# A change to a kernel

A Trainium2 kernel in raw Bass. Each change is traced through the code before it is run; then its result is given, and at the end why.

## The inputs

From the reference program:

~~~python
kernel_name = 'mk_recurrent_d2_jaxref_r4_be57a7'
~~~

The reference program's inputs, by name, type and shape:

~~~text
L0_attn_x: float32 [2, 2048, 256]
L0_attn_Wq: float32 [256, 256]
L0_attn_Wk: float32 [256, 256]
L0_attn_Wv: float32 [256, 256]
L0_attn_Wo: float32 [256, 256]
L0_ffn_router_w: float32 [256, 8]
L0_ffn_w1: float32 [8, 256, 1024]
L0_ffn_w2: float32 [8, 1024, 256]
L1_attn_W_qkv: float32 [256, 3072]
L1_attn_W_out: float32 [1024, 256]
L1_ffn_Wr: float32 [8, 256]
L1_ffn_We: float32 [8, 256, 256]
~~~

## The kernel

This version passes the check below. Parts that the changes do not touch are left out, as marked.

~~~python
from contextlib import ExitStack
import concourse.bass as bass
from concourse import mybir
F32 = mybir.dt.float32
BF16 = mybir.dt.bfloat16
F32R = mybir.dt.float32r
U32 = mybir.dt.uint32
I32 = mybir.dt.int32
ALU = mybir.AluOpType
ACT = mybir.ActivationFunctionType
X = mybir.AxisListType.X
P = 128
B, S, D = 2, 2048, 256
T = B * S
NT = T // P
CH = 512
TC = CH // P
# ... lines 18 to 22 left out
NEG = -1e30
HD = D // H
# ... lines 25 to 28 left out
GH = 4
HG = H // GH
KT = S // P
QC = S // CH
QR = 3 * HD
MR = QR + 2
HALF = P // 2
PARTS = ((0, 0), (0, 1), (1, 0))
DH = 64
J = H * DH
CAP1 = int(S * 2 / E * 1.5) + 1
def wait(eng, sem, value):
    if isinstance(value, int) and value <= 0:
        return
    eng.wait_ge(sem, value)
# ... lines 44 to 49 left out
class Chain:
    def __init__(self, eng, sem):
        self.eng, self.sem, self.base, self.k = eng, sem, 0, 0
    def link(self, ins):
        self.k += 1
        ins.then_inc(self.sem, 1)
        self.eng.wait_ge(self.sem, self.base + self.k)
class Stage:
    def __init__(self, nc, ctx, prefix=""):
        self.nc, self.ctx, self.prefix = nc, ctx, prefix
    def sb(self, name, shape, dt=F32):
        return self.ctx.enter_context(self.nc.sbuf_tensor(self.prefix + name, shape, dt))
    def ps(self, name, shape, dt=F32):
        return self.ctx.enter_context(self.nc.psum_tensor(self.prefix + name, shape, dt))
    def sem(self, name):
        return self.ctx.enter_context(self.nc.semaphore(self.prefix + name))
def build_constants(nc, keep):
    with ExitStack() as ctx:
        st = Stage(nc, ctx, "c_")
# ... lines 69 to 71 left out
        def _(pool):
            ch = Chain(pool, pool_step)
            ch.link(pool.memset(keep["identity"][:, :], 0.0))
            ch.link(pool.affine_select(out=keep["identity"][:, :], in_=keep["identity"][:, :], compare_op=ALU.not_equal,
                                       fill=1.0, base=0, pattern=[[-1, P]], channel_multiplier=1))
            ch.link(pool.tensor_copy(keep["identity16"][:, :], keep["identity"][:, :]))
            ch.link(pool.memset(keep["ones16"][:, :], 1.0))
            ch.link(pool.affine_select(out=keep["before16"][:, :], in_=keep["ones16"][:, :], compare_op=ALU.is_gt,
                                       fill=0.0, base=0, pattern=[[1, P]], channel_multiplier=-1))
            ch.link(pool.memset(keep["zero16"][:, :], 0.0))
            ch.link(pool.iota(keep["expert"][:, :, :], pattern=[[1, E], [0, NT]], base=0, channel_multiplier=0,
                              allow_small_or_imprecise_dtypes=True))
            ch.link(pool.iota(keep["expert8"][:, :, :], pattern=[[1, E], [0, NT]], base=E, channel_multiplier=0,
                              allow_small_or_imprecise_dtypes=True))
            for half, low_base in ((0, -HALF), (1, 0)):
                for part, base in ((slice(0, P), low_base), (slice(0, HALF), HALF * half)):
                    ch.link(pool.memset(keep["turn_halves"][part, half, :], 0.0))
                    ch.link(pool.affine_select(out=keep["turn_halves"][part, half, :], in_=keep["turn_halves"][part, half, :],
                                               compare_op=ALU.not_equal, fill=1.0, base=base, pattern=[[-1, P]],
                                               channel_multiplier=1))
# ... lines 92 to 100 stand in the diff
                v = keep[name][:, :, :].rearrange("p e (b t) -> p (e b) t", t=span)
                ch.link(pool.memset(v[:, :, 0:1], 0.0))
def first_max(vec, ch, keep, logits, out_max, equal, first, onehot):
    ch.link(vec.tensor_reduce(out_max, logits.rearrange("p e t -> p t e"), X, ALU.max))
    ch.link(vec.tensor_tensor(equal, logits, out_max.unsqueeze(1).to_broadcast([P, E, NT]), ALU.is_equal))
    ch.link(vec.scalar_tensor_tensor(out=equal, in0=equal, scalar=-float(E), in1=keep["expert8"][:, :, :],
                                     op0=ALU.mult, op1=ALU.add))
    ch.link(vec.tensor_reduce(first, equal.rearrange("p e t -> p t e"), X, ALU.min))
    ch.link(vec.tensor_tensor(onehot, keep["expert"][:, :, :], first.unsqueeze(1).to_broadcast([P, E, NT]), ALU.is_equal))
def places(vec, ch, keep, running, tile_before, tile_total, total, scanned, place):
    flat = "p e t -> p (e t)"
    ch.link(vec.tensor_copy(total, tile_total.rearrange("p (e t) -> p e t", e=E)))
    ch.link(vec.tensor_tensor_scan(scanned.rearrange(flat), keep[running][:, :, :].rearrange(flat), total.rearrange(flat),
                                   0.0, ALU.mult, ALU.add))
    ch.link(vec.tensor_tensor(scanned, scanned, total, ALU.subtract))
    ch.link(vec.tensor_tensor(place, scanned, tile_before.rearrange("p (e t) -> p e t", e=E), ALU.add))
# ... lines 117 to 131 left out
def inverse_root(vec, ch, out, value, half):
    ch.link(vec.tensor_scalar(value, value, EPS, None, ALU.add))
    ch.link(vec.tensor_scalar(half.bitcast(I32), value.bitcast(I32), 1, None, ALU.logical_shift_right))
    ch.link(vec.tensor_scalar(out.bitcast(I32), half.bitcast(I32), -1.0, float(0x5F3759DF), ALU.mult, ALU.add))
    for _ in range(3):
        ch.link(vec.scalar_tensor_tensor(out=half, in0=out, scalar=-0.5, in1=out, op0=ALU.mult, op1=ALU.mult))
        ch.link(vec.tensor_tensor(half, half, value, ALU.mult))
        ch.link(vec.scalar_tensor_tensor(out=out, in0=half, scalar=1.5, in1=out, op0=ALU.add, op1=ALU.mult))
ROOT_STEPS = 12
NORM_STEPS = ROOT_STEPS + 3
def layer_norm(vec, ch, src, dst, stats, mv, var, half, rstd, spare, before_write):
    for t in range(TC):
        ins = vec.bn_stats(stats[:, t, :], src[:, t, :])
    ch.link(ins)
    vec.memset(spare, 0.0)
    for t in range(TC):
        ins = vec.bn_aggr(mv[:, t, :], stats[:, t, :])
    ch.link(ins)
    ch.link(vec.tensor_copy(var, mv[:, :, 1]))
    inverse_root(vec, ch, rstd, var, half)
    before_write()
    for t in range(TC):
        ins = vec.tensor_scalar(dst[:, t, :], src[:, t, :], mv[:, t, 0:1], rstd[:, t:t + 1], ALU.subtract, ALU.mult)
    return ins
def stage_project(nc, io, keep, dram):
    with ExitStack() as ctx:
        st = Stage(nc, ctx, "p_")
# ... lines 159 to 166 left out
        half = st.sb("half", [P, 2, TC])
# ... lines 168 to 172 left out
        spare = st.sb("spare", [P, 1])
# ... lines 174 to 210 left out
        def _(sp):
# ... lines 212 to 220 left out
            def load_again(c, u):
                at = snap(sp, c * CH)
# ... lines 223 to 225 left out
            def store(c, u):
                at = snap(sp, c * CH)
# ... lines 228 to 248 left out
        def _(vec):
            vec.memset(keep["zero"][:, :], 0.0)
            ch = Chain(vec, dve_step)
            def split_weights():
                vec.wait_ge(weights_landed, 64)
                for n, (hi, lo, src) in enumerate(((wqk_r[0][:, :, :, :], wqk_r[1][:, :, :, :], wqk[:, :, :, :]),
# ... lines 255 to 257 left out
                    low_part(vec, lo, src, hi).then_inc(weights_split, 1)
            def normalise(c, n, u):
# ... lines 260 to 264 left out
                layer_norm(vec, ch, xin[:, u, :, :], xn[:, u, :, :], stats[:, u, :, :], mv[:, u, :, :], var[:, u, :],
                           half[:, u, :], rstd[:, u, :], spare[:, :], before_write).then_inc(xn_ready, 1)
# ... lines 267 to 308 left out
        def _(act):
# ... lines 310 to 333 left out
            act.activation(expd[:, :, :], shifted[:, :, :], ACT.Exp).then_inc(exp_ready, 1)
# ... lines 335 to 367 left out
def attention_steps():
    maxima, ends = [], []
    for c in range(QC):
        for g in range(GH // 2):
# ... lines 372 to 379 left out
    whole = sum(cost(u) for u in maxima)
    lead, at = 0, 0
    while at < LEAD * whole:
        at += cost(maxima[lead])
        lead += 1
    def flow(lo, hi, dg):
        for n in range(lo, hi):
            yield ("A", dg, *maxima[n])
            if n + 1 in ends:
                c = ends.index(n + 1)
                yield ("M", dg, c)
                yield ("MT", dg, c)
    def weave(ahead):
        pairs = [(c, j) for c in range(QC) for j in range(TC * (c + 1))]
        total = sum(width(*p) for p in pairs) * GH // 2
        ahead, steps, done, ahead_done, late = list(ahead), [], 0, 0, []
        def advance():
            nonlocal ahead_done
            while ahead and ahead_done * total < done * whole:
                u = ahead.pop(0)
                if u[0] == "A":
                    ahead_done += cost(u[2:])
                if u[0] == "MT":
                    late.append([u, 3])
                else:
                    steps.append(u)
        for n, (c, j) in enumerate(pairs):
            for g in range(GH // 2):
                steps.append(("S", c, j, g))
# ... lines 409 to 412 left out
                while late and late[0][1] <= 0:
                    steps.append(late.pop(0)[0])
            if n:
                pc, pj = pairs[n - 1]
                steps.append(("PV", pc, pj))
                if pj == TC * (pc + 1) - 1:
                    steps.append(("COPY", pc))
                    late.append([("O", pc), 3])
        c, j = pairs[-1]
        steps += ahead + [u for u, _ in late] + [("PV", c, j), ("COPY", c), ("O", c)]
        return steps
# ... lines 424 to 437 stand in the diff
    n_loads = q_loads * QC + k_loads
    M = GH * TC
    M_LANDED = 4 * 16
    with ExitStack() as ctx:
        st = Stage(nc, ctx, "a_")
        qa = [st.sb(f"qa{u}", [P, QC, GH // 2, CH], F32R) for u in range(2)]
        kb = [st.sb(f"kb{u}", [P, GH // 2, S], F32R) for u in range(2)]
        vg = [st.sb(f"vg{u}", [P, KT, GH, 32]) for u in range(2)]
        probs = st.sb("probs", [P, 4, 2, CH])
        best = st.sb("best", [P, QC, 2, M // 2, QC])
        neg = st.sb("neg", [P, M])
# ... lines 449 to 458 stand in the diff
        v_loaded = [st.sem(f"v_loaded{u}") for u in range(2)]
# ... lines 460 to 465 stand in the diff
        o_stored = [st.sem(f"o_stored{c}") for c in range(2)]
        dve_step = st.sem("dve_step")
        cleared, scattered = st.sem("cleared"), st.sem("scattered")
        block = ctx.enter_context(nc.Block())
        def bank_of(u, r):
            assert 2 * n_ring % RING == 0
            return ring[(r_head + u * n_ring + r) % RING]
        def half(e, rows):
            return slice(HALF * e, HALF * e + rows)
        primed = 1
        def groups(eng):
            with eng.Fori(0, HG - 1) as i:
                for u in range(2):
                    yield 2 * i + u, i, u, steps
            for u in range(2):
                yield 2 * (HG - 1) + u, HG - 1, u, (steps, last_steps)[u]
        def load_q(eng, first, u, signals):
            for c in range(QC):
                for r, part in enumerate(parts_q):
                    rows = dram["qk_parts"][0, part, bass.ds(first, GH * HD), u * S + c * CH:u * S + (c + 1) * CH]
                    for e in range(2):
                        at = HALF * e + r * HD
                        eng.dma_start(qa[u][at:at + HD, c, :, :].bitcast(F32), rows.rearrange("(g e d) n -> e d g n", e=2, d=HD)[e]
                                      ).then_inc(signals[c], 16)
        def load_k(eng, first, u, signal):
            for r, part in enumerate(parts_k):
                rows = dram["qk_parts"][1, part, bass.ds(first, GH * HD), u * S:(u + 1) * S]
                for e in range(2):
                    at = HALF * e + r * HD
                    eng.dma_start(kb[u][at:at + HD, :, :].bitcast(F32), rows.rearrange("(g e d) n -> e d g n", e=2, d=HD)[e]
                                  ).then_inc(signal, 16)
# ... lines 497 to 502 stand in the diff
            table = dram["expert_in"].rearrange("(p a) d -> p (a d)", p=P)
            n = table.shape[1] // CH
            for k in range(n):
                pool.dma_start(table[:, k * CH:(k + 1) * CH], keep["zero"][:, :]).then_inc(cleared, 16)
            pool.wait_ge(cleared, 16 * n)
            for t in range(NT):
# ... lines 509 to 514 stand in the diff
            def load(first, u):
                load_q(sp, first, u, [loaded[u]] * QC)
                load_k(sp, first, u, loaded[u])
                load_v(first, u)
            def load_v(first, u):
                for h in range(GH):
                    sp.dma_start(vg[u][:, :, h, 0:HD],
                                 dram["v"][u * S:(u + 1) * S, bass.ds(first + h * HD, HD)]
                                 .rearrange("(j p) d -> p j d", p=P)).then_inc(v_loaded[u], 16)
            def store_rows(u, c, r):
                sp.wait_ge(ring_taken, r + 1)
                for part in range(2):
                    for e in range(2):
                        at, n = HALF * e + QR + part, part * M + e * M // 2
                        sp.dma_start(qa[u][at:at + 1, c, :, :].bitcast(F32).rearrange("o g (i q) -> o (g i) q", q=P),
                                     neg_rows[n:n + M // 2, c % 2, :].bitcast(F32)).then_inc(m_landed[c], 16)
            load_q(sp, 0, 0, first_q)
            for u in range(2):
                for e in range(2):
                    at = HALF * e + QR
# ... lines 535 to 591 stand in the diff
                next_seen = False
                for s in order:
                    if s[0] == "A":
# ... lines 595 to 602 stand in the diff
                        r += 1
# ... lines 604 to 636 stand in the diff
                    elif s[0] == "O":
                        c = s[1]
# ... lines 639 to 645 stand in the diff
        @block.scalar
        def _(act):
            def store(g, i, u, c, r):
                act.wait_ge(ring_taken, r_head + g * n_ring + r + 1)
                act.dma_start(dram["attn0"][u * S + c * CH:u * S + (c + 1) * CH, bass.ds(i * GH * HD, GH * HD)]
                              .rearrange("(t p) d -> p t d", p=P),
                              oout[:, c % 2, :, :, :].rearrange("p t h d -> p t (h d)")).then_inc(o_stored[c % 2], 16)
            load_k(act, 0, 0, first_k)
            act.nop().then_inc(exp_done, primed)
            act.nop().then_inc(sums_copied, primed)
            for c in range(2):
                act.nop().then_inc(o_stored[c], 16 * primed)
            for g, i, u, order in groups(act):
# ... lines 659 to 665 stand in the diff
                        turned_at, r_turn = (idx, s[1], r), r + 1
# ... lines 667 to 698 stand in the diff
                                          negate=True))
                ch.link(vec.tensor_copy(neg_parts[:, 0, :], neg[:, :]))
                vec.tensor_tensor(neg_parts[:, 1, :], neg[:, :], neg_parts[:, 0, :].bitcast(F32), ALU.subtract
                                  ).then_inc(m_split, 1)
# ... lines 703 to 728 stand in the diff
                        _, dg, c = s
                        take_rows(c, at, bank, M_LANDED * (g + dg + (c >= 2)))
# ... lines 731 to 743 stand in the diff
    with ExitStack() as ctx:
        st = Stage(nc, ctx, "e_")
        w1 = [st.sb(f"w1_{u}", [P, KD, F]) for u in range(2)]
        w2 = [st.sb(f"w2_{u}", [P, FT, D]) for u in range(2)]
        w1_r = [[st.sb(f"w1_r{u}_{r}", [P, KD, F], F32R) for r in range(2)] for u in range(2)]
        w2_r = [[st.sb(f"w2_r{u}_{r}", [P, FT, D], F32R) for r in range(2)] for u in range(2)]
# ... lines 750 to 754 left out
        pst = [st.ps(f"pst{k}", [P, CAP0]) for k in range(KD)]
        psh = [st.ps(f"psh{k}", [P, CAP0]) for k in range(4)]
        psy = [st.ps(f"psy{k}", [P, D]) for k in range(2)]
# ... lines 758 to 894 left out
def stage_join(nc, io, keep, dram):
    with ExitStack() as ctx:
        st = Stage(nc, ctx, "j_")
# ... lines 898 to 910 left out
        half = st.sb("half", [P, 2, TC])
        rstd = st.sb("rstd", [P, 2, TC])
        spare = st.sb("spare", [P, 1])
# ... lines 914 to 920 left out
        pss = [st.ps(f"pss{k}", [P, 2, D]) for k in range(2)]
# ... lines 922 to 926 left out
        for k in range(KD):
            for n in range(3):
                at = slice(n * J, (n + 1) * J)
# ... lines 930 to 940 left out
        o_turned, ot_ready, s_ready, silu_ready = (st.sem("o_turned"), st.sem("ot_ready"), st.sem("s_ready"),
# ... lines 942 to 1009 left out
        def _(pe):
# ... lines 1011 to 1019 left out
            def front(c, n, u):
# ... lines 1021 to 1035 left out
                ins.then_inc(s_ready, 1)
# ... lines 1037 to 1052 left out
        def _(act):
# ... lines 1054 to 1059 left out
            def front(c, n, u):
                act.wait_ge(o_turned, c + 1)
                wait(act, s_ready, ago(c))
# ... lines 1063 to 1087 left out
            act.activation(small["ratio"][:, :], small["gap"][:, :], ACT.Exp).then_inc(ratio_ready, 1)
        @block.vector
        def _(vec):
            ch = Chain(vec, dve_step)
            def front(c, n, u):
                ch.base, ch.k = NORM_STEPS * c, 0
                vec.wait_ge(s_ready, c + 1)
# ... lines 1095 to 1102 left out
                vec.tensor_tensor(x1[:, u, :, :], xin[:, u, :, :], silu[:, u, :, :], ALU.add).then_inc(x1_ready, 1)
                vec.wait_ge(x1_ready, c + 1)
                layer_norm(vec, ch, x1[:, u, :, :], xn[:, u, :, :], stats[:, u, :, :], mv[:, u, :, :], var[:, u, :],
                           half[:, u, :], rstd[:, u, :], spare[:, :], lambda: wait(vec, x_turned, ago(c))
# ... lines 1107 to 1113 left out
            ch.link(vec.scalar_tensor_tensor(out=b["masked"], in0=b["onehot0"], scalar=-3.0e38, in1=L, op0=ALU.mult, op1=ALU.add))
# ... lines 1115 to 1130 left out
def window_steps():
# ... lines 1132 to 1134 left out
    steps = []
# ... lines 1136 to 1165 left out
    def within(self, order, n, who=None):
# ... lines 1167 to 1170 left out
def stage_windows(nc, io, keep, dram, out):
    steps = window_steps()
# ... lines 1173 to 1176 left out
    with ExitStack() as ctx:
        st = Stage(nc, ctx, "w_")
# ... lines 1179 to 1195 left out
        probs = st.sb("probs", [P, 4, 2, 2 * P])
# ... lines 1197 to 1202 left out
        pss = [st.ps(f"pss{k}", [P, 2, 2 * P]) for k in range(2)]
# ... lines 1204 to 1211 left out
        work_ready, s_ready, t_ready = st.sem("work_ready"), st.sem("s_ready"), st.sem("t_ready")
# ... lines 1213 to 1216 left out
        pv_done, ot_ready, y_ready, out_ready = st.sem("pv_done"), st.sem("ot_ready"), st.sem("y_ready"), st.sem("out_ready")
# ... lines 1218 to 1233 left out
        def rotary(eng, r, n, table):
# ... lines 1235 to 1239 left out
            half = slice((n % 2) * J // 2, (n % 2 + 1) * J // 2)
# ... lines 1241 to 1246 left out
        def _(sp):
# ... lines 1248 to 1250 left out
            def load_rope(at, u):
                sp.dma_start(rope[:, u, :, :], io["rope"][bass.ds(at, P), :, :]).then_inc(rope_landed[u], 16)
# ... lines 1253 to 1255 left out
            for t, u, i, order in tiles(sp):
                at = snap(sp, t * P)
# ... lines 1258 to 1265 left out
                sp.dma_start(out_rows[bass.ds(at, P), :], res[:, u, :]).then_inc(stored[u], 16)
# ... lines 1267 to 1269 left out
        def _(pool):
# ... lines 1271 to 1288 left out
            ch.link(pool.affine_select(out=own_mask[:, :], in_=own_mask[:, :], compare_op=ALU.is_ge, fill=NEG, base=0,
                                       pattern=[[-1, P]], channel_multiplier=1))
            for mask in (before_mask[:, :].unsqueeze(1), even_masks[:, :, :]):
                ch.link(pool.memset(mask, 0.0))
                ch.link(pool.affine_select(out=mask, in_=mask, compare_op=ALU.is_ge, fill=NEG, base=0,
                                           pattern=[[0, mask.shape[1]], [1, P]], channel_multiplier=-1))
# ... lines 1295 to 1302 left out
            for t, u, i, order in tiles(pool):
                ch.base, ch.k = start + t * 5, 0
                for s in order:
                    if s[0] == "N":
                        p = s[1]
                        wait(pool, inv_ready, PAIRS * t + p + 1)
                        pool.tensor_tensor(probs[:, p % 4, :, :], probs[:, p % 4, :, :],
                                           inv[:, :, p:p + 1].to_broadcast([P, 2, 2 * P]), ALU.mult).then_inc(p_ready, 1)
# ... lines 1311 to 1315 left out
        def _(pe):
            def bank_free(use, taken, order, t, n):
# ... lines 1318 to 1320 left out
                else:
                    before = [s for s in order if s[0] in use.kinds][n - 2]
                    who = emptier(before)
                    wait(pe, taken[who], use.emptied(who, t) + use.within(order, n - 1, who))
# ... lines 1325 to 1330 left out
            def project(n, bank, src):
                widths(bank, src, lambda r, k: wqkv[r][:, k, n * CH:(n + 1) * CH]).then_inc(work_ready, 1)
# ... lines 1333 to 1347 left out
            for t, u, i, order in tiles(pe):
                w = r = 0
                for s in order:
                    if s[0] == "S":
# ... lines 1352 to 1356 left out
                        mask = (even_masks[:, bass.ds(i, 1), :], before_mask[:, :].unsqueeze(1))[u]
# ... lines 1358 to 1363 left out
                        ins.then_inc(s_ready, 1)
# ... lines 1365 to 1388 left out
                    elif s[0] == "PV":
# ... lines 1390 to 1392 left out
                        wait(pe, turn_taken[who], turns.emptied(who, t) + turns.within(order, n + 1, who))
# ... lines 1394 to 1403 left out
                        ins.then_inc(pv_done, 1)
# ... lines 1405 to 1412 left out
        def _(act):
# ... lines 1414 to 1418 left out
            def high_turned(n, t, filled, bank, into):
                wait(act, t_ready, filled)
                wait(act, s_ready, PAIRS * (t + 1))
# ... lines 1422 to 1424 left out
                else:
                    for e in range(2):
                        head = slice(e * DH, (e + 1) * DH)
# ... lines 1428 to 1440 left out
            for t, u, i, order in tiles(act):
# ... lines 1442 to 1444 left out
                for s in order:
                    if s[0] == "S":
# ... lines 1447 to 1450 left out
                        wait(act, t_ready, turns.filled(t) + (turns.index(order, ("T", p - 4)) + 1 if p >= 4 else 0))
# ... lines 1452 to 1455 left out
                        if p == 1:
                            wait(act, pv_done, PAIRS * t)
# ... lines 1458 to 1464 left out
                    elif s[0] in ("T", "R"):
                        if s[0] == "T" and emptier(s) == "act":
                            wait(act, t_ready, turns.filled(t) + r + 1)
                            wait(act, pv_done, PAIRS * t + max(s[1] - 1, 0))
# ... lines 1469 to 1475 left out
                    elif s[0] == "PV" and s[1] % 4 == 3:
                        half = s[1] // 4
                        wait(act, pv_done, PAIRS * t + s[1] + 1)
                        if half == 0:
                            wait(act, y_ready, t)
                        act.copy(ot[:, 4 * half:4 * half + 4, :], pso[:, :, :]).then_inc(ot_ready, 1)
                    elif s[0] == "G":
                        act.wait_ge(work_taken["dve"], work.emptied("dve", t + 1))
                        wait(act, out_ready, t)
                        act.activation(sig[:, :], y[:, :], ACT.Exp, scale=-1.0).then_inc(sig_ready, 1)
        @block.vector
        def _(vec):
# ... lines 1488 to 1491 left out
                        ins = vec.tensor_copy(kd[u][r][:, two:two + 2, :, :], keep["zero"][:, :])
# ... lines 1493 to 1505 left out
            def low_turned(n, t, count, bank, into):
# ... lines 1507 to 1510 left out
                else:
                    for e in range(2):
                        head = slice(e * DH, (e + 1) * DH)
# ... lines 1514 to 1522 left out
            for t, u, i, order in tiles(vec):
                ch.base, ch.k = start + t * per_tile, 0
                w = r = 0
                for s in order:
                    if s[0] == "S":
                        p = s[1]
                        vec.wait_ge(s_ready, PAIRS * t + p + 1)
                        vec.tensor_reduce(top[:, :, p], pss[p % 2][:, :, :], X, ALU.max, negate=True).then_inc(top_ready, 1)
# ... lines 1531 to 1540 left out
                    elif s[0] == "E":
# ... lines 1542 to 1545 left out
                        for e in range(2):
                            weight = keep["coef"][:, bass.ds(t, 1), 2 * n + e:2 * n + e + 1].rearrange("p t e -> p (t e)")
                            part = psw[w % 2][:, e * D:(e + 1) * D]
                            if n == 0 and e == 0:
                                ins = vec.tensor_scalar(y[:, :], part, weight, None, ALU.mult)
                            else:
                                ins = vec.scalar_tensor_tensor(out=y[:, :], in0=part, scalar=weight, in1=y[:, :],
                                                               op0=ALU.mult, op1=ALU.add)
# ... lines 1554 to 1558 left out
                    elif s[0] in ("T", "R"):
                        if s[0] == "T" and emptier(s) == "dve":
                            wait(vec, t_ready, turns.filled(t) + r + 1)
                            wait(vec, pv_done, PAIRS * t + max(s[1] - 1, 0))
                            vec.tensor_copy(pt[:, s[1] % 2, :, :], pst[r % 2][:, :, :]).then_inc(turn_taken["dve"], 1)
                        elif s[0] == "R":
                            low_turned(s[1], t, 4 * (t + 1) + s[1] + 1, r % 2, 1 - u)
                        r += 1
                    elif s[0] == "G":
                        vec.wait_ge(sig_ready, t + 1)
                        ch.link(vec.tensor_scalar(sig[:, :], sig[:, :], 1.0, None, ALU.add))
                        ch.link(vec.reciprocal(sig[:, :], sig[:, :]))
                        ch.link(vec.tensor_tensor(sig[:, :], sig[:, :], y[:, :], ALU.mult))
                    elif s[0] == "OUT":
# ... lines 1573 to 1578 left out
                        vec.tensor_tensor(res[:, u, :], res[:, u, :], x1[:, u, :], ALU.add).then_inc(out_ready, 1)
def make_program(nc, io, out, upto=7):
# ... lines 1581 to 1589 left out
    with ExitStack() as ctx:
        st = Stage(nc, ctx)
        keep = {
# ... lines 1593 to 1595 left out
            "zero16": st.sb("zero16", [P, P], BF16),
# ... lines 1597 to 1599 left out
            "running0": st.sb("running0", [P, E, NT]),
            "running1": st.sb("running1", [P, E, NT]),
            "gate": st.sb("gate", [P, NT]),
            "slot_get": st.sb("slot_get", [P, NT], U32),
            "slot_put": st.sb("slot_put", [P, NT], U32),
            "zero": st.sb("zero", [P, CH]),
            "coef": st.sb("coef", [P, NT, E]),
# ... lines 1607 to 1613 stand in the diff
            build_constants(nc, keep)
            stage_project(nc, io, keep, dram)
            if upto >= 3:
                stage_attention(nc, io, keep, dram)
        if upto >= 4:
            stage_experts(nc, io, keep, dram)
# ... lines 1620 to 1627 left out
def declare(nc, inputs):
# ... lines 1629 to 1643 left out
    out = nc.dram_tensor("out_0", [B, S, D], F32, kind="ExternalOutput").ap()
    return named, io, out
def tables():
    import numpy as np
    inv_freq = (1.0 / np.power(np.float32(10000.0), np.arange(0, DH, 2, dtype=np.float32) / np.float32(DH))).astype(np.float32)
    angles = (np.arange(T) % S)[:, None] * inv_freq.astype(np.float64)[None, :]
# ... lines 1650 to 1659 left out
~~~

## The check

Each version is built for the chip and then run in the instruction-level simulator with its race detector on. The run must end, and the outputs must be finite and agree with the reference within bounds. A version can fail by a data race, a semaphore race, a deadlock, NaN or inf, wrong values, a read of memory that it has not written, or a refusal by the build. The simulator fills memory that was never written with NaN and refuses most reads of bytes that still belong to an earlier tile.

## Change 1, to the kernel above

~~~diff
--- before.py
+++ after.py
@@ -92,9 +92,6 @@
                     ch.link(pool.affine_select(out=keep["qk_halves"][part, half, :], in_=keep["zero16"][part, :],
                                                compare_op=ALU.is_ge, fill=NEG, base=base, pattern=[[-1, P]],
                                                channel_multiplier=1))
-                    ch.link(pool.affine_select(out=keep["kq_halves"][part, half, :], in_=keep["zero16"][part, :],
-                                               compare_op=ALU.is_ge, fill=NEG, base=-base, pattern=[[1, P]],
-                                               channel_multiplier=-1))
             ch.link(pool.memset(keep["ones32"][:, :], 1.0))
             for name, span in (("running0", NT), ("running1", NT // B)):
                 ch.link(pool.memset(keep[name][:, :, :], 1.0))
@@ -424,14 +421,15 @@
     head = list(flow(0, lead, 0))
     stream = list(flow(lead, len(maxima), 0)) + list(flow(0, lead, 1))
     return head, weave(stream), weave(flow(lead, len(maxima), 0))
-RING = 2
+RING = 3
 LEAD = 0.5
 def stage_attention(nc, io, keep, dram):
     head, steps, last_steps = attention_steps()
-    in_ring = ("A", "MT", "O")
-    r_head, n_ring = (sum(u[0] in in_ring for u in order) for order in (head, steps))
+    in_ring = {"A": 2, "MT": 1, "O": 1}
+    r_head, n_ring = (sum(in_ring.get(u[0], 0) for u in order) for order in (head, steps))
+    n_diagonal = QC * TC * GH // 2
     m_head = sum(u[0] == "M" for u in head)
-    n_s = sum(u[0] == "S" for u in steps) * 2
+    n_s = sum(u[0] == "S" for u in steps)
     n_pv = sum(u[0] == "PV" for u in steps)
     parts_q, parts_k = (0, 0, 1), (0, 1, 0)
     q_loads, k_loads = 2 * len(parts_q), 2 * len(parts_k)
@@ -449,10 +447,11 @@
         neg_parts = st.sb("neg_parts", [P, P // M, M], F32R)
         neg_rows = st.sb("neg_rows", [2 * M, 2, P], F32R)
         sums = st.sb("sums", [P, CH])
+        past = st.sb("past", [P, P], I32)
         inv = st.sb("inv", [P, TC, GH])
         oout = st.sb("oout", [P, 2, TC, GH, HD])
-        ring = [st.ps(f"ring{k}", [P, 2, CH]) for k in range(RING)]
-        pss = [st.ps(f"pss{k}", [P, CH]) for k in range(3)]
+        ring = [st.ps(f"ring{k}", [P, CH]) for k in range(RING)]
+        pss = [st.ps(f"pss{k}", [P, 2, CH]) for k in range(2)]
         acc = st.ps("acc", [P, CH])
         loaded = [st.sem(f"loaded{u}") for u in range(2)]
         first_k, first_q = st.sem("first_k"), [st.sem(f"first_q{c}") for c in range(QC)]
@@ -460,6 +459,7 @@
         set_up, ones_set = st.sem("set_up"), st.sem("ones_set")
         ring_full, ring_taken = st.sem("ring_full"), st.sem("ring_taken")
         s_ready, exp_done, pv_done = st.sem("s_ready"), st.sem("exp_done"), st.sem("pv_done")
+        future_cleared = st.sem("future_cleared")
         sums_copied = st.sem("sums_copied")
         m_split = st.sem("m_split")
         m_landed = [st.sem(f"m_landed{c}") for c in range(QC)]
@@ -497,6 +497,9 @@
         @block.gpsimd
         def _(pool):
             ch = Chain(pool, set_up)
+            ch.link(pool.memset(past[:, :], -1))
+            ch.link(pool.affine_select(out=past[:, :], in_=past[:, :], compare_op=ALU.is_ge, fill=0, base=0,
+                                       pattern=[[1, P]], channel_multiplier=-1))
             for u in range(2):
                 ch.link(pool.memset(vg[u][:, :, :, :], 0.0))
                 ch.link(pool.memset(vg[u][:, :, :, HD:HD + 1], 1.0))
@@ -509,6 +512,18 @@
                 pool.indirect_dma_start(dram["expert_in"], bass.IndirectOffsetOnAxis(ap=keep["slot_put"][:, t:t + 1], axis=0),
                                         keep["xn_all"][:, t, :], None, bounds_check=E * CAP0 - 1, oob_is_err=False
                                         ).then_inc(scattered, 16)
+            for g, i, u, order in groups(pool):
+                idx = 0
+                for s in order:
+                    if s[0] == "S":
+                        _, c, j, hp = s
+                        if j >= TC * c:
+                            lo = (j - TC * c) * P
+                            pool.wait_ge(exp_done, primed + g * n_s + idx + 1)
+                            block_probs = probs[:, idx % GH, :, lo:lo + P].bitcast(I32)
+                            pool.tensor_tensor(block_probs, block_probs, past[:, :].unsqueeze(1).to_broadcast([P, 2, P]),
+                                               ALU.bitwise_and).then_inc(future_cleared, 1)
+                        idx += 1
             pool.wait_ge(scattered, 16 * NT)
         @block.sync
         def _(sp):
@@ -535,57 +550,65 @@
                     sp.dma_start(kb[u][at:at + 2, :, :].bitcast(F32).rearrange("o g (k n) -> o (g k) n", n=CH),
                                  keep["ones32"][0:2, :].unsqueeze(1).to_broadcast([2, GH // 2 * S // CH, CH])
                                  ).then_inc(ones_set, 16)
-            sp.wait_ge(set_up, 4)
+            sp.wait_ge(set_up, 6)
             load_v(0, 0)
-            for r, s in enumerate(s for s in head if s[0] in in_ring):
+            r = 0
+            for s in head:
                 if s[0] == "MT":
                     store_rows(0, s[2], r)
+                r += in_ring.get(s[0], 0)
             for g, i, u, order in groups(sp):
                 if not (isinstance(g, int) and g == 2 * HG - 1):
                     first = snap(sp, (i + u) * GH * HD)
                     sp.wait_ge(pv_done, primed + g * n_pv)
                     load(first, 1 - u)
-                for r, s in enumerate(s for s in order if s[0] in in_ring):
+                r = 0
+                for s in order:
                     if s[0] == "MT":
                         store_rows((u + s[1]) % 2, s[2], r_head + g * n_ring + r)
+                    r += in_ring.get(s[0], 0)
             for c in range(2):
                 sp.wait_ge(o_stored[c], 16 * (primed + QC * HG))
         @block.tensor
         def _(pe):
-            def masked(bank, e, x, mask, stop):
-                return pe.matmul(bank, keep["turn_halves"][half(e, HALF), x, :], keep[mask][half(e, HALF), x, :],
+            def masked(bank, e, x, stop):
+                return pe.matmul(bank, keep["turn_halves"][half(e, HALF), x, :], keep["qk_halves"][half(e, HALF), x, :],
                                  start=False, stop=stop)
-            def a_step(u, s, r, bank):
+            def a_step(u, s, r, banks):
                 _, dg, g, i, k = s
                 keys = min(CH, (i + 1) * P - k * CH)
                 diagonal = k == i // TC
-                wait(pe, ring_taken, r + 1 - RING)
+                wait(pe, ring_taken, r + 2 - RING)
                 for e in range(2):
-                    ins = pe.matmul(bank[:, e, 0:keys], qa[u][half(e, QR), i // TC, g, (i % TC) * P:(i % TC + 1) * P],
+                    ins = pe.matmul(banks[e][:, 0:keys], qa[u][half(e, QR), i // TC, g, (i % TC) * P:(i % TC + 1) * P],
                                     kb[u][half(e, QR), g, k * CH:k * CH + keys], start=True, stop=not diagonal)
+                    if not diagonal:
+                        ins.then_inc(ring_full, 1)
                 if diagonal:
                     for x in range(2):
                         for e in range(2):
-                            ins = masked(bank[:, e, keys - P:keys], e, x, "qk_halves", x == 1)
-                ins.then_inc(ring_full, 1)
+                            ins = masked(banks[e][:, keys - P:keys], e, x, x == 1)
+                            if x == 1:
+                                ins.then_inc(ring_full, 1)
             def m_turn(n, r, bank):
                 pe.wait_ge(m_split, n + 1)
                 wait(pe, ring_taken, r + 1 - RING)
-                pe.transpose(bank[:, 0, 0:P], neg_parts[:, :, :].bitcast(F32).rearrange("p r n -> p (r n)"),
+                pe.transpose(bank[:, 0:P], neg_parts[:, :, :].bitcast(F32).rearrange("p r n -> p (r n)"),
                              keep["identity"][:, :]).then_inc(ring_full, 1)
             pe.nop().then_inc(pv_done, primed)
             pe.wait_ge(first_k, 16 * k_loads)
-            m, chunk = 0, -1
-            for r, s in enumerate(s for s in head if s[0] in in_ring):
+            m, chunk, r = 0, -1, 0
+            for s in head:
                 if s[0] == "A":
                     if s[3] // TC != chunk:
                         chunk = s[3] // TC
                         pe.wait_ge(first_q[chunk], 16 * q_loads)
-                    a_step(0, s, r, ring[r % RING])
+                    a_step(0, s, r, [ring[(r + e) % RING] for e in range(2)])
                 if s[0] == "MT":
                     m_turn(m, r, ring[r % RING])
                     m += 1
-            pe.wait_ge(set_up, 4)
+                r += in_ring.get(s[0], 0)
+            pe.wait_ge(set_up, 6)
             pe.wait_ge(ones_set, 64)
             for g, i, u, order in groups(pe):
                 idx = pv = m = r = 0
@@ -595,8 +618,8 @@
                         if s[1] == 1 and not next_seen:
                             next_seen = True
                             pe.wait_ge(loaded[1 - u], 16 * n_loads * (i + 1))
-                        a_step((u + s[1]) % 2, s, r_head + g * n_ring + r, bank_of(u, r))
-                        r += 1
+                        a_step((u + s[1]) % 2, s, r_head + g * n_ring + r, [bank_of(u, r + e) for e in range(2)])
+                        r += 2
                     elif s[0] == "MT":
                         m_turn(m_head + g * QC + m, r_head + g * n_ring + r, bank_of(u, r))
                         m += 1
@@ -604,33 +627,28 @@
                     elif s[0] == "S":
                         _, c, j, hp = s
                         lo = max(0, j - TC * c) * P
-                        diagonal = j >= TC * c
                         if j == 0 and hp == 0:
                             pe.wait_ge(m_landed[c], M_LANDED * (g + 1))
                         pe.wait_ge(exp_done, primed + g * n_s + max(idx - 1, 0))
                         for e in range(2):
-                            ins = pe.matmul(pss[(idx + e) % 3][:, lo:CH], kb[u][half(e, MR), hp, j * P:(j + 1) * P],
-                                            qa[u][half(e, MR), c, hp, lo:CH], start=True, stop=not diagonal)
-                            if not diagonal:
-                                ins.then_inc(s_ready, 1)
-                        if diagonal:
-                            for x in range(2):
-                                for e in range(2):
-                                    ins = masked(pss[(idx + e) % 3][:, lo:lo + P], e, x, "kq_halves", x == 1)
-                                    if x == 1:
-                                        ins.then_inc(s_ready, 1)
-                        idx += 2
+                            ins = pe.matmul(pss[idx % 2][:, e, lo:CH], kb[u][half(e, MR), hp, j * P:(j + 1) * P],
+                                            qa[u][half(e, MR), c, hp, lo:CH], start=True, stop=True)
+                        ins.then_inc(s_ready, 1)
+                        idx += 1
                     elif s[0] == "PV":
                         _, c, j = s
                         lo = max(0, j - TC * c) * P
-                        pe.wait_ge(exp_done, primed + g * n_s + GH * (pv + 1))
+                        if j < TC * c:
+                            pe.wait_ge(exp_done, primed + g * n_s + GH // 2 * (pv + 1))
+                        else:
+                            pe.wait_ge(future_cleared, g * n_diagonal + GH // 2 * (j + 1))
                         if c == 0 and j == 0:
                             pe.wait_ge(v_loaded[u], 16 * GH * (i + 1))
                         if j == 0:
                             pe.wait_ge(sums_copied, primed + g * QC + c)
                         for h in range(GH):
                             ins = pe.matmul(acc[32 * h:32 * h + 32, lo:CH], vg[u][:, j, h, :],
-                                            probs[:, 2 * (pv % 2) + h // 2, h % 2, lo:CH],
+                                            probs[:, GH // 2 * (pv % 2) + h // 2, h % 2, lo:CH],
                                             start=(j == 0), stop=(j == TC * (c + 1) - 1))
                         ins.then_inc(pv_done, 1)
                         pv += 1
@@ -639,7 +657,7 @@
                         pe.wait_ge(sums_copied, primed + g * QC + c + 1)
                         pe.wait_ge(ring_taken, r_head + g * n_ring + r + 1 - RING)
                         for t in range(TC):
-                            ins = pe.transpose(bank_of(u, r)[:, 0, t * P:(t + 1) * P], sums[:, t * P:(t + 1) * P],
+                            ins = pe.transpose(bank_of(u, r)[:, t * P:(t + 1) * P], sums[:, t * P:(t + 1) * P],
                                                keep["identity"][:, :])
                         ins.then_inc(ring_full, 1)
                         r += 1
@@ -659,7 +677,7 @@
                 idx = r = pv = r_turn = 0
                 turned_at = None
                 for s in order:
-                    if turned_at and idx >= turned_at[0] + 6:
+                    if turned_at and idx >= turned_at[0] + 3:
                         store(g, i, u, *turned_at[1:])
                         turned_at = None
                     if s[0] == "O":
@@ -667,32 +685,32 @@
                     if s[0] == "S":
                         _, c, j, hp = s
                         lo = max(0, j - TC * c) * P
-                        act.wait_ge(pv_done, primed + g * n_pv + max(idx // GH - 1, 0))
-                        for e in range(2):
-                            act.wait_ge(s_ready, g * n_s + idx + 1)
-                            act.activation(probs[:, (idx // 2) % 4, e, lo:CH], pss[idx % 3][:, lo:CH], ACT.Exp
-                                           ).then_inc(exp_done, 1)
-                            idx += 1
+                        act.wait_ge(pv_done, primed + g * n_pv + max(idx // (GH // 2) - 1, 0))
+                        act.wait_ge(s_ready, g * n_s + idx + 1)
+                        act.activation(probs[:, idx % GH, :, lo:CH], pss[idx % 2][:, :, lo:CH], ACT.Exp
+                                       ).then_inc(exp_done, 1)
+                        idx += 1
                     elif s[0] == "PV":
                         pv += 1
                     elif s[0] == "COPY":
                         act.wait_ge(pv_done, primed + g * n_pv + pv)
                         act.wait_ge(ring_full, r_head + g * n_ring + r_turn)
                         act.copy(sums[:, :], acc[:, :]).then_inc(sums_copied, 1)
-                    elif s[0] in in_ring:
-                        r += 1
+                    if s[0] in in_ring:
+                        r += in_ring[s[0]]
                 store(g, i, u, *turned_at[1:])
         @block.vector
         def _(vec):
             ch = Chain(vec, dve_step)
             per_group = 2 * QC + QC
             ch_head = 2 * m_head + 1
-            def take(s, r, bank):
+            def take(s, r, banks):
                 _, _, g, i, k = s
                 keys = min(CH, (i + 1) * P - k * CH)
-                vec.wait_ge(ring_full, r + 1)
-                vec.tensor_reduce(best[:, i // TC, :, g * TC + i % TC, k], bank[:, :, 0:keys], X, ALU.max
-                                  ).then_inc(ring_taken, 1)
+                for e in range(2):
+                    vec.wait_ge(ring_full, r + e + 1)
+                    vec.tensor_reduce(best[:, i // TC, e, g * TC + i % TC, k:k + 1], banks[e][:, 0:keys], X, ALU.max
+                                      ).then_inc(ring_taken, 1)
             def split(c, r):
                 vec.wait_ge(ring_taken, r)
                 ch.link(vec.tensor_reduce(neg[:, :], best[:, c, :, :, 0:c + 1].rearrange("p e n k -> p (e n) k"), X, ALU.max,
@@ -703,26 +721,26 @@
             def take_rows(c, r, bank, landed):
                 vec.wait_ge(ring_full, r + 1)
                 wait(vec, m_landed[(c - 2) % QC], landed)
-                vec.tensor_copy(neg_rows[:, c % 2, :], bank[0:2 * M, 0, 0:P]).then_inc(ring_taken, 1)
+                vec.tensor_copy(neg_rows[:, c % 2, :], bank[0:2 * M, 0:P]).then_inc(ring_taken, 1)
             for rest in range(2, P // M):
                 ins = vec.tensor_copy(neg_parts[:, rest, :], keep["zero"][:, 0:M])
             ch.link(ins)
             r = 0
             for s in head:
                 if s[0] == "A":
-                    take(s, r, ring[r % RING])
+                    take(s, r, [ring[(r + e) % RING] for e in range(2)])
                 elif s[0] == "M":
                     split(s[2], r)
                 elif s[0] == "MT":
                     take_rows(s[2], r, ring[r % RING], 0)
-                r += s[0] in in_ring
+                r += in_ring.get(s[0], 0)
             for g, i, u, order in groups(vec):
                 ch.base, ch.k = ch_head + g * per_group, 0
                 r = 0
                 for s in order:
                     at, bank = r_head + g * n_ring + r, bank_of(u, r)
                     if s[0] == "A":
-                        take(s, at, bank)
+                        take(s, at, [bank_of(u, r + e) for e in range(2)])
                     elif s[0] == "M":
                         split(s[2], at)
                     elif s[0] == "MT":
@@ -731,13 +749,13 @@
                     elif s[0] == "O":
                         c = s[1]
                         vec.wait_ge(ring_full, at + 1)
-                        t4 = bank[:, 0, :].rearrange("p (t h x) -> p t h x", t=TC, h=GH)
+                        t4 = bank[:, :].rearrange("p (t h x) -> p t h x", t=TC, h=GH)
                         ch.link(vec.reciprocal(inv[:, :, :], t4[:, :, :, HD:HD + 1].rearrange("p t h x -> p t (h x)")))
                         vec.wait_ge(o_stored[c % 2], 16 * (primed + 2 * g + c // 2))
                         vec.tensor_tensor(oout[:, c % 2, :, :, :], t4[:, :, :, 0:HD],
                                           inv[:, :, :].unsqueeze(3).to_broadcast([P, TC, GH, HD]), ALU.mult
                                           ).then_inc(ring_taken, 1)
-                    r += s[0] in in_ring
+                    r += in_ring.get(s[0], 0)
 def stage_experts(nc, io, keep, dram):
     ST = CAP0 // P
     PIECES = 2 * KD
@@ -1607,7 +1625,7 @@
         }
         with ExitStack() as front:
             early = Stage(nc, front)
-            for name in ("turn_halves", "qk_halves", "kq_halves"):
+            for name in ("turn_halves", "qk_halves"):
                 keep[name] = early.sb(name, [P, 2, P], BF16)
             keep["ones32"] = early.sb("ones32", [P, CH])
             keep["xn_all"] = early.sb("xn_all", [P, NT, D])
~~~

### Trace

1. The hunks in order.
 - build_constants: drops `kq_halves`.
 - Setup: `RING = 3`; `in_ring` becomes weights (A 2, MT 1, O 1); adds `n_diagonal`; `n_s` is halved.
 - Allocation: new `past` I32 [128,128]; `ring` is 3 tiles of [P,CH]; `pss` is 2 tiles of [P,2,CH].
 - New semaphore `future_cleared`.
 - Pool: builds `past`, then runs a per-group loop that ANDs diagonal blocks of `probs`.
 - SP: `set_up` wait becomes 6; weighted `r`.
 - PE: `a_step` takes two banks; S writes one two-bank tile with no mask; PV waits on `future_cleared` for diagonals.
 - ACT: one Exp per S; store delay 3.
 - DVE: `take` reduces each bank separately; `best[..., k:k+1]`; 2-D bank views.
 - make_program: `kq_halves` is no longer allocated.

2. Space. Each `ring` tile is 512 fp32 = 2 KiB, one bank: three banks. Each `pss` tile is 4 KiB, two banks: four. `acc` is one. That is 8, exactly the PSUM the Trainium skill gives. In SBUF `past` adds 512 B per partition and `kq_halves` (2*128*2 B) frees 512 B.

3. Ring constants. `MR` needs 3*HD+2 rows within HALF = 64, and `vg` has 32 columns for HD+1, which fits HD = 16, H = 16, HG = 4. The body of `attention_steps` that fills `maxima` is partly left out. The printed key formula gives k = 0..i//4 for 16 tiles, 40 per g, so 80 A steps over two g. Weighted: 160 + 4 MT + 4 O = 168 = `n_ring`. Does `assert 2 * n_ring % RING == 0` hold? 336 % 3 = 0, so it does, and the bank sequence repeats correctly across Fori trips.

4. Ring reuse. An A at use r writes uses r and r+1. The older occupants are r-3 and r-2, so `ring_taken` must reach r-1; `wait(pe, ring_taken, r + 2 - RING)` is r-1. At r = 0 it is skipped, at r = 2 it waits 1 (use 0 taken; use 2 is an empty bank, use 3 returns to bank 0). MT and O need use r-3, count r-2 = `r + 1 - RING`. These agree.

5. Ring counts. A non-diagonal A increments `ring_full` after each e; a diagonal one increments only for `x == 1`, again once per e. Both give 2. DVE waits `r + e + 1` and increments `ring_taken` per bank. Could DVE read bank e=0 while PE still writes it? In the diagonal case the order is base e0, base e1, x0e0, x0e1, x1e0 (inc), x1e1 (inc). After the first increment only bank e1 is being written. The Trainium skill states that MATMULs complete in program order, and different banks do not collide.

6. Ring index followers. SP, PE, ACT and DVE all add `in_ring` weights after using `r`. `store_rows` waits `r + 1` at the MT position. ACT sets `r_turn = r + 1` at O before its own `r +=`, and the `elif` that became `if` still reaches O, A and MT exactly once. `split` waits `ring_taken >= r`, which covers both banks of each prior A. `best` output [P,1] matches a reduction of [P,keys].

7. PSUM for S. The pairs number 4+8+12+16 = 40, so `n_s` = 80 and `n_pv` = 40. S number idx writes `pss[idx % 2]`, last read by Exp idx-2. The wait `primed + g*n_s + max(idx-1, 0)` covers Exps 0..idx-2. At idx 0 of a later group all 80 previous Exps are done. 80 is even, so parity carries. The only `s_ready` increment is on e=1; in-order completion covers e=0. The two e halves go to separate banks. The base matmul is now whole, with `stop=True`, so nothing is left open.

8. Probability slots. Exp idx writes slot idx % 4 = 2*(pair%2)+hp; PV reads `GH // 2 * (pv % 2) + h // 2`, half h % 2: the same mapping. Overwriting pair n's slots needs PV n-2, count n-1; ACT waits `max(idx // 2 - 1, 0)` = n-1. At n = 0 and 1 it waits for all of the previous group. At n = 39 it waits 38, so PVs 0..37 are done.

9. Pool's in-place write. Pool waits `exp_done >= primed + g*80 + idx + 1`, so Exp idx has completed. Diagonal j runs over 4c..4c+3, hence 0..15 once each, two hp per j: 32 per group = `n_diagonal`. PV waits `g*32 + 2*(j+1)`: for j = 0 it is 2, for j = 5 (c = 1) 12, for j = 15 32. Each is precisely the increments up to both hp of that j. Can ACT overwrite a slot while Pool is on it? ACT waits for that pair's PV, which waited for Pool. Non-diagonal PVs wait `exp_done` for 2*(pv+1) Exps directly. Ordered both ways.

10. Cycle check. PE issues S(n), then PV(n-1). PV(n-1) needs Pool, Pool needs Exps of pair n-1, these need PV(n-3), already issued before S(n-1). Pool enters its loop after `cleared` and issuing the scatters; neither depends on this stage's PE. The `scattered` wait is merely later. No cycle closes.

11. `past`. Memset -1, then affine_select keeps where q - p >= 0 and puts 0 elsewhere. Probs have keys on partitions and queries on the free axis, so query >= key is kept: the causal rule. The block starts at lo = (j-4c)*128, matching Exp's `lo:CH`. Each setup op goes through `ch.link`, which waits before the next, so the cross-core warning about Pool does not bite. Links are 2 + 2*2 = 6; both `set_up` waits became 6, so the ones columns of `vg` are written before use.

12. Legality of the AND. All three operands are SBUF, int32 views of 4-byte data, shape [P,2,P]; Pool touches no PSUM. AND with all ones keeps fp32 bits if it acts on raw bits. The Trainium skill describes raw-bit mode for VectorE and native integer adds on GpSimd; it does not say whether GpSimd takes a 32-bit bitwise AND. This stays open as a possible refusal, not a shown one.

13. Unmasked Exp. Future keys may score above the row's maximum, so their Exp may exceed 1. Only a gap near 88 would overflow; the input scales are not printed. An AND with 0 clears even inf, unlike a multiply. The row sums use the cleared blocks, through the ones column of `vg`.

14. ACT store. `turned_at[0] + 3` counts the halved idx. At least several S steps lie between O's (c = 1 alone has 16), and the last store is after the loop, so no O is lost. DVE's O waits an older `o_stored`.

15. Weighing. Counts, banks and slots close. The riskiest new access is Pool's in-place write of `probs`, closed by `pool.wait_ge(exp_done, primed + g * n_s + idx + 1)` and `pe.wait_ge(future_cleared, ...)`. The residual risk is refusal of the GpSimd bitwise op, then overflow of an unmasked Exp. The forecast is a pass.

Verdict before the run: it passes the check (chance of passing: 68 in 100).

### Result

The version was refused by the build.

~~~text
AssertionError: tensor_tensor on nc.gpsimd: bitwise_and on dt.int32 tiles has no Pool-engine integer datapath (neuron-cc: NCC_EBIR039 "Integer operation bitwise_and with dtype int32 not supported on Pool engine"); the 32-bit integer ops there are add, subtract, mult, divide and pow; the bit-vector ops and bypass run on nc.vector.tensor_tensor, mod and abs_max on neither engine's tensor_tensor
  line 1675, in kernel: make_program(nc, io, out)
  line 1635, in make_program: stage_attention(nc, io, keep, dram)
  line 497, in stage_attention: @block.gpsimd
  line 524, in _: pool.tensor_tensor(block_probs, block_probs, past[:, :].unsqueeze(1).to_broadcast([P, 2, P]),
~~~

## Trying a fix

Step 12 left this open: the message refuses `bitwise_and` on `dt.int32` in `pool.tensor_tensor`, added at line 524. Pool needs a selection it supports; `affine_select` clears the same causal triangle in place, keeps `future_cleared`, and makes `past` and its two `set_up` links unnecessary.

~~~diff
--- before.py
+++ after.py
@@ -448,5 +448,4 @@
         neg_rows = st.sb("neg_rows", [2 * M, 2, P], F32R)
         sums = st.sb("sums", [P, CH])
-        past = st.sb("past", [P, P], I32)
         inv = st.sb("inv", [P, TC, GH])
         oout = st.sb("oout", [P, 2, TC, GH, HD])
@@ -498,7 +497,4 @@
         def _(pool):
             ch = Chain(pool, set_up)
-            ch.link(pool.memset(past[:, :], -1))
-            ch.link(pool.affine_select(out=past[:, :], in_=past[:, :], compare_op=ALU.is_ge, fill=0, base=0,
-                                       pattern=[[1, P]], channel_multiplier=-1))
             for u in range(2):
                 ch.link(pool.memset(vg[u][:, :, :, :], 0.0))
@@ -521,7 +517,7 @@
                             lo = (j - TC * c) * P
                             pool.wait_ge(exp_done, primed + g * n_s + idx + 1)
-                            block_probs = probs[:, idx % GH, :, lo:lo + P].bitcast(I32)
-                            pool.tensor_tensor(block_probs, block_probs, past[:, :].unsqueeze(1).to_broadcast([P, 2, P]),
-                                               ALU.bitwise_and).then_inc(future_cleared, 1)
+                            block_probs = probs[:, idx % GH, :, lo:lo + P]
+                            pool.affine_select(out=block_probs, in_=block_probs, compare_op=ALU.is_ge, fill=0.0, base=0,
+                                               pattern=[[0, 2], [1, P]], channel_multiplier=-1).then_inc(future_cleared, 1)
                         idx += 1
             pool.wait_ge(scattered, 16 * NT)
@@ -551,5 +547,5 @@
                                  keep["ones32"][0:2, :].unsqueeze(1).to_broadcast([2, GH // 2 * S // CH, CH])
                                  ).then_inc(ones_set, 16)
-            sp.wait_ge(set_up, 6)
+            sp.wait_ge(set_up, 4)
             load_v(0, 0)
             r = 0
@@ -609,5 +605,5 @@
                     m += 1
                 r += in_ring.get(s[0], 0)
-            pe.wait_ge(set_up, 6)
+            pe.wait_ge(set_up, 4)
             pe.wait_ge(ones_set, 64)
             for g, i, u, order in groups(pe):
~~~

The select keeps q - p >= 0 for both heads, as the `even_masks` code already does with the same pattern shape. It still signals `future_cleared` once per diagonal S, so 32 per group holds. Four `set_up` links remain, matching both waits; without `past`, SBUF use falls by 512 bytes per partition. The remaining risks are an overflow of the unmasked Exp and a fault in the reworked ring that the refusal hid; neither seems likely. Chance of passing: 88 in 100.

The patched version passed the check.

The pass confirms that the build accepts the Pool `affine_select` and that the simulator finds no race, no deadlock and values within bounds; the patched version was not run on a chip. The patch cures the fault and adds no wait. It gives up only the mask tile `past` and the bitwise form of the clearing. That inf would be cleared by the AND, as step 13 says, was not tested separately.

## Why change 1 failed

The build message sets the rule: on 32-bit integer tiles a Pool `tensor_tensor` may be add, subtract, mult, divide or pow, while the bit-vector ops run on `nc.vector.tensor_tensor`. Before the change Pool did no work on `probs`: TensorE added the `kq_halves` mask into the scores ahead of the Exp, so the printed attention code needed no bitwise op.

On a chip. The build refuses this version, so no program exists and nothing reaches a chip.

The trace in hindsight. Step 12 met the deciding line and left it "open as a possible refusal"; step 15 named that refusal first among the residual risks, yet forecast a pass. Memory and shape were checked, but the combination of engine, op and dtype was not settled, though the printed line gave all of it. The Trainium skill's page on the Vector engine's scalar operands and raw-bit mode describes exact AND on the 32-bit lane for that engine. That was no support for the same op on Pool.

Step 13's suspicion, an unmasked Exp that might overflow, did not fail here: the patched version keeps that Exp and replaces the future entries afterwards. Other input scales were not run. The counts in steps 3, 7 and 9 hold (168 ring uses, 80 S steps, 32 diagonals), given the 80 A steps that step 3 inferred, since the lines that fill `maxima` are left out.

To carry over. When a change puts a bitwise op on int32 views into a Pool `tensor_tensor`, check engine, op and dtype together before tracing semaphores: the message allows only add, subtract, mult, divide and pow there in 32-bit integers. A causal zeroing on that engine can be a float `affine_select`, as the patched version shows.
